# A change to a kernel

A Trainium2 kernel in raw Bass. Each change is traced through the code before it is run; then its result is given, and at the end why.

## The inputs

From the reference program:

~~~python
kernel_name = 'mk_gnn_preln_d1_gnn_r8_5211be'
_drawn_inputs = setup_inputs
def setup_inputs(seed: int=0):
    np.random.seed(seed)
    _w = jnp.asarray
    def _rec_inputs():
        import jax
        import jax.numpy as jnp
        _gk = jax.random.key(seed)
        x = -0.000202 + 1 * jax.random.normal(jax.random.fold_in(_gk, 1), (12500, 64), jnp.float32)
        src = jax.random.randint(jax.random.fold_in(_gk, 2), (400000,), 0, 12500, jnp.int32)
        dst = jax.random.randint(jax.random.fold_in(_gk, 3), (400000,), 0, 12500, jnp.int32)
        _o = jnp.argsort(dst, stable=True)
        src = src[_o]
        dst = dst[_o]
        edge_weight1 = 9.9816e-05 + 0.999782 * jax.random.normal(jax.random.fold_in(_gk, 12), (400000, 1), jnp.float32)
        return (x, src, dst, edge_weight1)
    x, src, dst, edge_weight1 = _rec_inputs()
    def _L0_gnn_setup():
        import jax, jax.numpy as jnp
        import numpy as np
        N = 12500
        E = 156250
        H = 64
        T = 2
        def _gru_cell(inp, h, Wih, bih, Whh, bhh):
            gi = inp @ Wih.T + bih
            gh = h @ Whh.T + bhh
            i_r, i_z, i_n = jnp.split(gi, 3, axis=1)
            h_r, h_z, h_n = jnp.split(gh, 3, axis=1)
            r = jax.nn.sigmoid(i_r + h_r)
            z = jax.nn.sigmoid(i_z + h_z)
            n = jnp.tanh(i_n + r * h_n)
            return (1.0 - z) * n + z * h
        key = jax.random.key(seed)
        ks = jax.random.split(key, 10)
        s = 0.1
        return {'x': jax.random.normal(ks[0], (N, H), dtype=jnp.float32), 'edge_index': jax.random.randint(ks[1], (2, E), 0, N, dtype=jnp.int64), 'edge_attr': jax.random.normal(ks[2], (E, 1), dtype=jnp.float32), 'msg_W': jax.random.normal(ks[3], (T, H, 2 * H + 1), dtype=jnp.float32) * s, 'msg_b': jax.random.normal(ks[4], (T, H), dtype=jnp.float32) * s, 'gru_Wih': jax.random.normal(ks[5], (T, 3 * H, H), dtype=jnp.float32) * s, 'gru_bih': jax.random.normal(ks[6], (T, 3 * H), dtype=jnp.float32) * s, 'gru_Whh': jax.random.normal(ks[7], (T, 3 * H, H), dtype=jnp.float32) * s, 'gru_bhh': jax.random.normal(ks[8], (T, 3 * H), dtype=jnp.float32) * s}
    _L0_gnn_all = _L0_gnn_setup()
    _L0_gnn_in = {k: v for k, v in _L0_gnn_all.items() if k in ('msg_W', 'msg_b', 'gru_Wih', 'gru_bih', 'gru_Whh', 'gru_bhh')}
    del _L0_gnn_all
    return {'x': x, 'src': src, 'dst': dst, 'edge_weight1': edge_weight1, 'L0_gnn_msg_W': _L0_gnn_in['msg_W'], 'L0_gnn_msg_b': _L0_gnn_in['msg_b'], 'L0_gnn_gru_Wih': _L0_gnn_in['gru_Wih'], 'L0_gnn_gru_bih': _L0_gnn_in['gru_bih'], 'L0_gnn_gru_Whh': _L0_gnn_in['gru_Whh'], 'L0_gnn_gru_bhh': _L0_gnn_in['gru_bhh']}
def setup_inputs(seed=0):
    import zlib
    import numpy as np
    out = dict(_drawn_inputs(seed))
    spreads = {}
    factors = {}
    for name, (base, spread) in spreads.items():
        noise = np.random.default_rng([zlib.crc32(name.encode()), seed]).standard_normal(out[name].shape)
        drawn = base * np.exp(spread * noise) if base else spread * noise
        out[name] = jnp.asarray(drawn.astype(out[name].dtype))
    for name, factor in factors.items():
        out[name] = (out[name] * factor).astype(out[name].dtype)
    return out
~~~

## The kernel

This version passes the check below. Parts that the changes do not touch are left out, as marked.

~~~python
from contextlib import ExitStack
import concourse.bass as bass
from concourse import mybir
P = 128
F32 = mybir.dt.float32
F16 = mybir.dt.float16
BF16 = mybir.dt.bfloat16
I32 = mybir.dt.int32
I16 = mybir.dt.int16
U8 = mybir.dt.uint8
ALU = mybir.AluOpType
ACT = mybir.ActivationFunctionType
AX = mybir.AxisListType
EPS = 1e-5
SLOTS = 64
# ... lines 16 to 24 left out
        self.engine, self.sem, self.at = engine, sem, 0
# ... lines 26 to 29 left out
def wait(engine, sem, value):
    if not isinstance(value, int) or value > 0:
        engine.wait_ge(sem, value)
# ... lines 33 to 43 left out
def tiles_per_chunk(tiles, nodes, node_tiles):
    edges = tiles * P
    fits = [k for k in range(1, tiles + 1)
            if tiles % k == 0 and k * P * nodes <= 0.8 * P * edges and k * P <= 0.52 * SLOTS * node_tiles]
# ... lines 48 to 50 left out
def along(t, n):
    return t.rearrange("p (a o) -> p a o", o=1).broadcast_to([t.shape[0], t.shape[1], n])
def across(t, n):
    return t.rearrange("p (o b) -> p o b", o=1).broadcast_to([t.shape[0], n, t.shape[1]])
def build(nc, x, src, dst, attr, msg_W, msg_b, Wih, bih, Whh, bhh, out):
    N, H = x.shape
# ... lines 57 to 61 left out
    ET = E // P
    CT = tiles_per_chunk(ET, N, NT)
    C = ET // CT
    TP = -(-CT // 2)
    RP = min(4, CT // 2)
    R0, R1 = CT // 2 * 2 - 2 * RP, CT // 2 * 2
    NG = -(-RP // 2)
    PIECES = [(p0, p1) for p0, p1 in ((-(-TP * k // 4), -(-TP * (k + 1) // 4)) for k in range(4)) if p1 > p0]
# ... lines 70 to 84 left out
    with ExitStack() as ctx:
# ... lines 86 to 89 left out
        def sb(name, shape, dt=F32, scope=ctx):
            return scope.enter_context(nc.sbuf_tensor(fresh(name), shape, dt))
        def ps(name, shape, dt=F32, scope=ctx):
            return scope.enter_context(nc.psum_tensor(fresh(name), shape, dt))
        def sem(name):
            return ctx.enter_context(nc.semaphore(name))
# ... lines 96 to 108 left out
        parts_dram = [dram(f"parts_dram{b}", [NP, 2 * H], F16) for b in range(2)]
        lanes_dram = dram("lanes_dram", [NT, NQ * QC * SLOTS], F16)
        h = sb("h", [P, NT, HA])
        ident = sb("ident", [P, P])
        earlier = sb("earlier", [P, P])
# ... lines 114 to 119 left out
        ones = sb("ones", [P, P])
        zeros = sb("zeros", [P, HA])
        wmsg = sb("wmsg", [H, ROUNDS, 2 * H + 2])
        wmsg_parts = sb("wmsg_parts", [H, ROUNDS, 2 * H])
        pick = sb("pick", [HA, 2])
        w_sum = sb("w_sum", [P, ROUNDS, G])
        w_node = sb("w_node", [HA, ROUNDS, 4 * H + G])
        iota = sb("iota", [P, P], F16)
        degree = sb("degree", [P, NT])
        at_slot = sb("at_slot", [P, NT, JP], I16)
        src_lane = at_slot[:].bitcast(F16)
        attr_slot = sb("attr_slot", [P, NT, JP])
        rows_now = sb("rows_now", [P, C, 2 * H], F16)
        first = sb("first", [1, C], I32)
        spans = sb("spans", [1, C], I32)
        misfit = sb("misfit", [1, 1], I32)
        padded = sem("padded")
        edges_in = sem("edges_in")
        const = sem("const")
        rows_in = sem("rows_in")
        inputs = sem("inputs")
        cleared = sem("cleared")
        var_ready = sem("var_ready")
        std_ready = sem("std_ready")
        turned = sem("turned")
        gate_w = sem("gate_w")
        biases = sem("biases")
        folded = sem("folded")
        fold_used = sem("fold_used")
        parts_ready = sem("parts_ready")
        dve_own = sem("dve_own")
        high_ready = sem("high_ready")
        rest_ready = sem("rest_ready")
        low_ready = sem("low_ready")
        parts_out = sem("parts_out")
        N_CONST, N_INPUTS, N_BIASES = 9, 16 * (2 + 2 * ROUNDS), 16 * 3 * ROUNDS
        loop_scope = ctx.enter_context(ExitStack())
        attr_e = sb("attr_e", [P, C, 2 * TP], scope=loop_scope)
# ... lines 158 to 164 stand in the diff
        dst_i = sb("dst_i", [P, C, CT], I32, scope=edge_scope)
        prep_scope = ctx.enter_context(ExitStack())
        wih = sb("wih", [H, 3, ROUNDS, H], scope=prep_scope)
        whh = sb("whh", [H, 3, ROUNDS, H], scope=prep_scope)
        wihT = sb("wihT", [H, ROUNDS, G], scope=prep_scope)
        bias = sb("bias", [HA, ROUNDS, 4 * H], scope=prep_scope)
        wide = sb("wide", [P, NT, H], scope=prep_scope)
        total, mean, var, std, newton, rstd = [sb(n, [P, NT], scope=prep_scope)
                                               for n in ("total", "mean", "var", "std", "newton", "rstd")]
        iota_i = sb("iota_i", [P, P], I32, scope=prep_scope)
        ps_a = ps("ps_a", [P, 512], scope=prep_scope)
        ps_b = ps("ps_b", [P, 512], scope=prep_scope)
        with nc.Block() as block:
            @block.sync
            def _(sp):
                with nc.allow_non_contiguous_dma(reason="small weights"):
                    sp.wait_ge(padded, 1)
                    sp.dma_start(h[:, 0:NT - 1, 0:H],
                                 x[0:(NT - 1) * P, :].rearrange("(t p) f -> p t f", p=P)).then_inc(rows_in, 16)
                    sp.dma_start(h[0:TAIL, NT - 1, 0:H], x[(NT - 1) * P:N, :]).then_inc(rows_in, 16)
                    sp.dma_start(dst_i[:], dst.rearrange("(c p t) -> p c t", p=P, t=CT)).then_inc(edges_in, 16)
                    sp.dma_start(src_i[:], src.rearrange("(c p t) -> p c t", p=P, t=CT)).then_inc(edges_in, 16)
                    sp.dma_start(attr_e[:, :, 0:CT], attr.rearrange("(c p t) o -> p c (t o)", p=P, t=CT)).then_inc(edges_in, 16)
                    sp.wait_ge(edges_in, 48)
            @block.gpsimd
            def _(pool):
                nc.gpsimd.memset(h[:, NT - 1, 0:H], 0.0).then_inc(padded, 1)
                nc.gpsimd.iota(lane_no_i[:], pattern=[[0, 1]], base=0, channel_multiplier=1).then_inc(const, 1)
                nc.gpsimd.iota(iota_i[:], pattern=[[1, P]], base=0, channel_multiplier=0).then_inc(const, 1)
                nc.gpsimd.memset(zeros[:], 0.0).then_inc(const, 1)
                nc.gpsimd.memset(ones[:], 1.0).then_inc(const, 1)
                pool.wait_ge(const, 4)
                nc.gpsimd.affine_select(out=ident[:], in_=ones[:], compare_op=ALU.is_equal, fill=0.0, base=0,
                                        pattern=[[-1, P]], channel_multiplier=1).then_inc(const, 1)
                nc.gpsimd.affine_select(out=earlier[:], in_=ones[:], compare_op=ALU.is_gt, fill=0.0, base=0,
                                        pattern=[[-1, P]], channel_multiplier=1).then_inc(const, 1)
                nc.gpsimd.affine_select(out=later[:], in_=ones[:], compare_op=ALU.is_gt, fill=0.0, base=0,
                                        pattern=[[1, P]], channel_multiplier=-1).then_inc(const, 1)
# ... lines 203 to 248 left out
            def _(dve):
                step = Chain(dve, dve_own)
                rows = h[:, :, 0:H]
                def per_row(t):
                    return t[:].rearrange("p (t o) -> p t o", o=1).broadcast_to([P, NT, H])
# ... lines 254 to 261 left out
                step(nc.vector.tensor_reduce(total[:], rows, AX.X, ALU.add))
                step(nc.vector.tensor_scalar(mean[:], total[:], 1.0 / H, None, ALU.mult))
                step(nc.vector.tensor_tensor(rows, rows, per_row(mean), ALU.subtract))
                step(nc.vector.tensor_tensor(wide[:], rows, rows, ALU.mult))
                step(nc.vector.tensor_reduce(total[:], wide[:], AX.X, ALU.add))
                nc.vector.tensor_scalar(var[:], total[:], 1.0 / H, EPS, ALU.mult, ALU.add).then_inc(var_ready, 1)
                dve.wait_ge(std_ready, 1)
                step(nc.vector.reciprocal(newton[:], std[:]))
                step(nc.vector.tensor_tensor(newton[:], newton[:], var[:], ALU.mult))
                step(nc.vector.tensor_tensor(newton[:], newton[:], std[:], ALU.add))
                step(nc.vector.tensor_scalar(newton[:], newton[:], 0.5, None, ALU.mult))
                step(nc.vector.reciprocal(rstd[:], newton[:]))
                step(nc.vector.tensor_tensor(rows, rows, per_row(rstd), ALU.mult))
# ... lines 275 to 277 left out
                nc.vector.tensor_scalar(wmsg_parts[:, :, H:2 * H], wmsg[:, :, 0:H], 1.0 / LO, None,
                                        ALU.mult).then_inc(parts_ready, 1)
                dve.wait_ge(gate_w, 3 * ROUNDS)
                dve.wait_ge(biases, N_BIASES)
                for r in range(ROUNDS):
                    step(nc.vector.tensor_tensor(w_node[:, r, 0:4 * H], w_node[:, r, 0:4 * H], bias[:, r, :], ALU.add))
                    dve.wait_ge(folded, r + 1)
                    nc.vector.tensor_copy(w_sum[:, r, :], ps_a[:, 0:G]).then_inc(fold_used, 1)
                    nc.vector.scalar_tensor_tensor(out=w_node[:, r, 0:G], in0=ps_b[0:HA, 0:G], scalar=pick[:, 0:1],
                                                   in1=w_node[:, r, 0:G], op0=ALU.mult, op1=ALU.add).then_inc(fold_used, 1)
                    nc.vector.tensor_scalar(w_node[:, r, 4 * H:4 * H + G], ps_b[0:HA, 0:G], pick[:, 1:2], None,
                                            ALU.mult).then_inc(fold_used, 1)
        prep_scope.close()
        part_i = sb("part_i", [P, C, CT], I32, scope=edge_scope)
        lane_f = sb("lane_f", [P, C, CT], scope=edge_scope)
        CE = C + C % 2
        tile_T = sb("tile_T", [P, CT, CE], F16, scope=edge_scope)
        twins_T = (lane_f[:].rearrange("p c t -> p (c t)").bitcast(F16)[:, 0:CT * CE]
                   .rearrange("p (t c) -> p t c", t=CT))
        alike = sb("alike", [P, CT, CE], F16, scope=edge_scope)
# ... lines 298 to 306 left out
        with nc.Block() as block:
# ... lines 308 to 321 left out
                sp.wait_ge(parts_out, 16)
            @block.tensor
            def _(te):
                te.wait_ge(firstf_ready, 1)
                nc.tensor.matmul(ps_first[:, 0:C], ones[0:1, :], firstf[:], start=True, stop=True).then_inc(first_ps, 1)
            @block.vector
            def _(dve):
                step = Chain(dve, dve_edges)
                dve.wait_ge(edges_in, 48)
                step(nc.vector.tensor_copy(firstf[:], dst_i[0:1, :, 0]))
                step(nc.vector.tensor_scalar(firstf[:], firstf[:], float(NP - P), 0.0, ALU.min, ALU.max))
                nc.vector.tensor_copy(first[:], firstf[:]).then_inc(firstf_ready, 1)
                dve.wait_ge(firstf_ready, 1)
                step(nc.vector.tensor_scalar(lastf[:], firstf[:], float(2 * P - 1), None, ALU.add))
                step(nc.vector.tensor_copy(spans[:], lastf[:]))
                step(nc.vector.tensor_scalar(spans[:], spans[:], 7, None, ALU.arith_shift_right))
                dve.wait_ge(first_ps, 1)
                step(nc.vector.tensor_copy(first_all[:], ps_first[:, 0:C]))
                step(nc.vector.tensor_copy(lane_f[:], dst_i[:]))
                step(nc.vector.tensor_tensor(lane_f[:], lane_f[:], along(first_all[:], CT), ALU.subtract))
                step(nc.vector.tensor_reduce(stray[:, 0:1], lane_f[:], AX.XY, ALU.max))
                step(nc.vector.tensor_reduce(stray[:, 1:2], lane_f[:], AX.XY, ALU.min))
                step(nc.vector.tensor_scalar(part_i[:], src_i[:], P - 1, None, ALU.bitwise_and))
                if CT % 2:
                    step(nc.vector.memset(code[:, :, CT:], 0.0))
                    step(nc.vector.memset(attr_e[:, :, CT:], 0.0))
                    step(nc.vector.memset(tile_e[:, :, CT:], -1.0))
                step(nc.vector.tensor_scalar(lane_f[:], lane_f[:], 1.0, None, ALU.add))
                step(nc.vector.tensor_copy(code[:, :, 0:CT], part_i[:]))
                step(nc.vector.scalar_tensor_tensor(out=code[:, :, 0:CT], in0=code[:, :, 0:CT], scalar=float(P),
                                                    in1=lane_f[:], op0=ALU.mult, op1=ALU.add))
                step(nc.vector.tensor_scalar(part_i[:], src_i[:], 7, None, ALU.arith_shift_right))
                if C % 2:
                    step(nc.vector.memset(tile_T[:, :, C:], 0.0))
                step(nc.vector.tensor_copy(tile_T[:, :, 0:C], part_i[:].rearrange("p c t -> p t c")))
                step(nc.vector.tensor_copy(tile_e[:, :, 0:CT], part_i[:]))
                step(nc.vector.memset(twins_T, 0.0))
                for d in range(1, CT):
# ... lines 360 to 366 stand in the diff
        edge_scope.close()
        iota_tiles = sb("iota_tiles", [P, NT, 2], F16, scope=loop_scope)
        iota_slots = sb("iota_slots", [P, SLOTS, 2], F16, scope=loop_scope)
        below_big = sb("below_big", [P, 1], scope=loop_scope)
        lift = sb("lift", [P, P], F16, scope=loop_scope)
        unit16 = sb("unit16", [P, P], F16, scope=loop_scope)
        before16 = sb("before16", [P, P], F16, scope=loop_scope)
        pair = range(2)
        onehot = [sb(f"onehot{b}", [P, TP, NT, 2], F16, scope=loop_scope) for b in pair]
        slot1 = [sb(f"slot1{b}", [P, TP, SLOTS, 2], F16, scope=loop_scope) for b in pair]
# ... lines 377 to 383 stand in the diff
        ps_count_bank = [ps(f"ps_count{b}", [P, 512], scope=loop_scope) for b in pair]
        ps_slots_bank = [ps(f"ps_slots{b}", [P, 512], scope=loop_scope) for b in pair]
        ps_check = ps("ps_check", [P, 512], scope=loop_scope)
        ps_before = [t[:, 0:NT] for t in ps_before_bank]
        ps_count = [t[:, 0:4 * NT].rearrange("p (t s) -> p t s", t=4) for t in ps_count_bank]
        ps_slots = [t[:, 0:NT] for t in ps_slots_bank]
        mats = sem("mats")
        onehot_ready = sem("onehot_ready")
        onehot32_ready = sem("onehot32_ready")
        before_ps = sem("before_ps")
        before_ready = sem("before_ready")
        count_ps = sem("count_ps")
        top_ready = sem("top_ready")
        top_act = sem("top_act")
        rank_ready = sem("rank_ready")
        slot_ready = sem("slot_ready")
        made = sem("made")
        last_codes = sem("last_codes")
# ... lines 402 to 408 stand in the diff
            return (placed_vals[b][:, 2 * p0:2 * p1, v, :].rearrange("p (g k) s -> p g k s", k=2),
                    slot1[b][:, p0:p1, :, :].rearrange("p g s k -> p g k s"),
                    values[:, bass.ds(c, 1), 2 * p0:2 * p1].rearrange("p (o s) (g k) -> p (o g) k s", s=1, k=2)
                    .broadcast_to([P, p1 - p0, 2, SLOTS]))
        def more_after(c):
            return not (isinstance(c, int) and c == C - 1)
        def group(g):
            return range(R0 // 2 + 2 * g, min(R0 // 2 + 2 * g + 2, R1 // 2))
        with nc.Block() as block:
            @block.sync
            def _(sp):
                with sp.Fori(0, C) as c:
                    at = sp.value_load(first[0:1, bass.ds(c, 1)], min_val=0, max_val=NP - P)
                    sp.dma_start(rows_now[:, bass.ds(c, 1), :].rearrange("p o f -> p (o f)"),
                                 parts_dram[0][bass.ds(at, P), :]).then_inc(windows_in, 16)
                sp.wait_ge(windows_in, 16 * C)
            @block.tensor
            def _(te):
                te.wait_ge(mats, 4)
                def place(c, b):
                    te.wait_ge(onehot32_ready, c + 1)
                    wait(te, slots_kept, 2 * (c - 1))
                    for n, (p0, p1) in enumerate(PIECES):
                        if n < len(PIECES) - 1:
                            te.wait_ge(placed_ready, BY_POOL * c + 2 * n + 2)
                        else:
                            te.wait_ge(placed_ready, BY_POOL * (c + 1))
                            te.wait_ge(last_codes, c + 1)
                        for t in range(2 * p0, min(2 * p1, CT)):
                            last = nc.tensor.matmul(ps_slots[b][:], placed_vals[b][:, t, :, :].rearrange("p v s -> p (v s)"),
                                                    onehot32[b][:, t // 2, t % 2, :], start=(t == 0), stop=(t == CT - 1))
                    last.then_inc(slots_ps, 1)
# ... lines 441 to 446 stand in the diff
                    last.then_inc(before_ps, 1)
                count_lanes(0, 0)
                def body(c, b, half):
                    te.wait_ge(before_ready, c + 1)
                    for g in range(NG):
                        wait(te, top_act, c * NG + g - 1)
                        n = len(group(g)) * 2
                        out = ps_count[(b * NG + g) % 2][:, 0:n, :]
                        nc.tensor.matmul(out, unit16[:], across(lanes_before[b][:], n), start=True, stop=False)
                        nc.tensor.matmul(out, lift[:], onehot[b][:, group(g)[0]:group(g)[-1] + 1, :, :]
                                         .rearrange("p g s k -> p g k s"), start=False, stop=True).then_inc(count_ps, 1)
                    if more_after(c):
                        count_lanes(c + 1, 1 - b)
                    if past(c, 1):
                        place(c - 1, 1 - b)
                in_pairs(te, C - 1, body)
                body(C - 1, (C - 1) % 2, (C - 1) // 2)
                place(C - 1, (C - 1) % 2)
            @block.scalar
            def _(act):
                def keep(c, b, half):
                    act.wait_ge(slots_ps, c + 1)
                    lanes = slice(b * SLOTS, b * SLOTS + SLOTS)
                    plain(nc.scalar.activation(at_slot[lanes, :, bass.ds(half, 1)].rearrange("p s o -> p (s o)"),
                                               ps_slots[b][0:SLOTS, :], ACT.Copy)).then_inc(slots_kept, 1)
                    plain(nc.scalar.activation(attr_slot[lanes, :, bass.ds(half, 1)].rearrange("p s o -> p (s o)"),
                                               ps_slots[b][SLOTS:2 * SLOTS, :], ACT.Copy)).then_inc(slots_kept, 1)
                act.wait_ge(mats, 4)
# ... lines 475 to 481 stand in the diff
                    wait(act, rank_ready, c - 1)
                    for g in range(NG):
                        act.wait_ge(count_ps, c * NG + g + 1)
                        wait(act, top_act, c * NG)
                        for k in range(2 * len(group(g))):
                            t = 2 * group(g)[0] + k
                            last = nc.scalar.activation(ps_count[(b * NG + g) % 2][:, k, :], ps_count[(b * NG + g) % 2][:, k, :], ACT.Relu,
                                                        bias=below_big[:, 0:1], accum_out=top[b][:, t:t + 1])
                        last.then_inc(top_act, 1)
                    if more_after(c):
                        take_before(c + 1, 1 - b)
                    wait(act, slots_ps, c - 1)
                    nc.scalar.activation(onehot32[b][:], onehot[b][:].rearrange("p g s k -> p g k s"),
                                         ACT.Copy).then_inc(onehot32_ready, 1)
                    if past(c, 1):
                        keep(c - 1, 1 - b, half - 1 + b)
                in_pairs(act, C - 1, body)
                body(C - 1, (C - 1) % 2, (C - 1) // 2)
                keep(C - 1, (C - 1) % 2, (C - 1) // 2)
            @block.gpsimd
            def _(pool):
                def body(c, b, half):
                    pool.wait_ge(slot_ready, c + 1)
                    wait(pool, slots_ps, c - 1)
                    for p0, p1 in PIECES:
                        if p1 < TP:
                            plain(nc.gpsimd.tensor_tensor(*product(c, b, p0, p1, 0), ALU.mult)).then_inc(placed_ready, 1)
                        plain(nc.gpsimd.tensor_tensor(*product(c, b, p0, p1, 1), ALU.mult)).then_inc(placed_ready, 1)
                in_pairs(pool, C, body)
            @block.vector
            def _(dve):
                nc.vector.tensor_scalar(lift[:], ident[:], BIG, None, ALU.mult).then_inc(mats, 1)
# ... lines 514 to 524 stand in the diff
                    wait(dve, onehot32_ready, c - 1)
                    nc.vector.tensor_tensor(onehot[b][:],
                                            iota_tiles[:].rearrange("p (o s) k -> p o s k", o=1).broadcast_to([P, TP, NT, 2]),
                                            tile_e[:, bass.ds(c, 1), :].rearrange("p (o s) (g k) -> p (o g) s k", s=1, k=2)
                                            .broadcast_to([P, TP, NT, 2]), ALU.is_equal).then_inc(onehot_ready, 1)
                def ranks(c, b):
                    dve.wait_ge(onehot_ready, c + 1)
# ... lines 532 to 557 stand in the diff
                        hot(c + 1, 1 - b)
                    ranks(c, b)
# ... lines 560 to 566 stand in the diff
        over = sb("over", [3, 4], scope=loop_scope)
        dve_check = sem("dve_check")
        over_ready = sem("over_ready")
        over_ps = sem("over_ps")
        with nc.Block() as block:
            @block.tensor
            def _(te):
                te.wait_ge(check_ready, 1)
                nc.tensor.transpose(ps_check[0:3, 0:P], check[:], ident[:]).then_inc(check_ps, 1)
                te.wait_ge(over_ready, 1)
                nc.tensor.matmul(ps_check[0:1, P:P + 1], over[:, 3:4], ones[0:3, 0:1], start=True, stop=True).then_inc(over_ps, 1)
# ... lines 578 to 584 stand in the diff
                dve.wait_ge(check_ps, 1)
                step(nc.vector.tensor_reduce(over[:, 2:3], ps_check[0:3, 0:P], AX.X, ALU.max))
                nc.vector.tensor_scalar(over[:, 3:4], over[:, 2:3], 0.0, None, ALU.is_gt).then_inc(over_ready, 1)
                dve.wait_ge(over_ps, 1)
                step(nc.vector.tensor_scalar(misfit[:], ps_check[0:1, P:P + 1], 1.0, None, ALU.min))
        loop_scope.close()
        windows_scope = ctx.enter_context(ExitStack())
        rows_next = sb("rows_next", [P, C, 2 * H], F16, scope=windows_scope)
        rows_of = (rows_now, rows_next)
        slot_scope = windows_scope.enter_context(ExitStack())
        dst_i16 = sb("dst_i16", [P, NT, JP], I16, scope=slot_scope)
        src_i16 = sb("src_i16", [P, NT, JP], I16, scope=slot_scope)
        dst_lane = sb("dst_lane", [P, J, NT], scope=slot_scope)
        lanes_T = [sb(f"lanes_T{b}", [NT, UJ * P], F16, scope=slot_scope) for b in pair]
        ps_lanes = [ps(f"ps_lanes{b}", [P, UJ * P], scope=slot_scope) for b in pair]
        unpacked = sem("unpacked")
        lanes_ps = sem("lanes_ps")
        lanes_ready = sem("lanes_ready")
        lanes_out = [sem(f"lanes_out{b}") for b in pair]
        dve_unpack = sem("dve_unpack")
        with nc.Block() as block:
            @block.vector
            def _(dve):
                step = Chain(dve, dve_unpack)
                step(nc.vector.tensor_scalar(at_slot[:], at_slot[:], -1.0, None, ALU.add))
                step(nc.vector.tensor_scalar(dst_i16[:].bitcast(I32), at_slot[:].bitcast(I32), (P - 1) * 0x10001, None,
                                             ALU.bitwise_and))
                nc.vector.tensor_copy(dst_lane[:], dst_i16[:, :, 0:J].rearrange("p s j -> p j s")).then_inc(unpacked, 1)
                step(nc.vector.tensor_scalar(src_i16[:].bitcast(I32), at_slot[:].bitcast(I32), 7, 0x1ff * 0x10001,
                                             ALU.arith_shift_right, ALU.bitwise_and))
                step(nc.vector.tensor_copy(src_lane, src_i16[:]))
            @block.tensor
            def _(te):
                te.wait_ge(unpacked, 1)
                for u in range(NU):
                    wait(te, lanes_ready, u - 1)
                    for k, j in enumerate(pairs_of(u)):
                        last = nc.tensor.transpose(ps_lanes[u % 2][0:NT, k * P:(k + 1) * P], dst_lane[:, j, :], ident[:])
                    last.then_inc(lanes_ps, 1)
# ... lines 624 to 631 left out
            def _(sp):
# ... lines 633 to 636 left out
                for b in pair:
# ... lines 638 to 647 left out
        def sums_round(r, scope):
            hcur, sumT, hT, gi, rz, tn, cand = gru_buffers(scope)
            lanes = [sb(f"lanes{q}", [P, QC * SLOTS], F16, scope=scope) for q in range(NQ)]
            dst1 = [sb(f"dst1{q}", [P, QC * SLOTS], F16, scope=scope) for q in range(NQ)]
            src1 = [sb(f"src1{q}", [P, UQ, P, UJ], F16, scope=scope) for q in range(NQ)]
            rows = [sb(f"rows{b}", [P, UJ, 2 * H], F16, scope=scope) for b in range(4)]
            x_rows = attr_slot[:].rearrange("p s j -> p (s j)")[:, 0:NT * H].rearrange("p (t f) -> p t f", t=NT)
            out_rows = [sb(f"out_rows{b}", [P, H], scope=scope) for b in range(2)]
            new_parts = [sb(f"new_parts{b}", [P, 2 * H], F16, scope=scope) for b in range(2)]
# ... lines 657 to 660 left out
            iota_units = sb("iota_units", [P, P, UJ], F16, scope=scope)
            nothing = sb("nothing", [P, P], F16, scope=scope)
# ... lines 663 to 682 left out
            def fetch_lanes(engine, s):
                for q in range(NQ):
                    wait(engine, dst1_ready, (s - 1) * NQ + q + 1)
                    n = min((q + 1) * QC, 2 * J) - q * QC
                    plain(engine.dma_start(lanes[q][:, 0:n * SLOTS],
                                           lanes_dram[bass.ds(s, 1), q * QC * SLOTS:(q * QC + n) * SLOTS]
                                           .broadcast_to([P, n * SLOTS]))).then_inc(lanes_in[q], 16)
            def done_with(s, q):
                return (s - 1) * NU + units_of(q)[-1] + 1
            with nc.Block() as block:
                @only(block.sync, TENSOR_PATH)
                def _(sp):
# ... lines 695 to 704 left out
                    with sp.Fori(0, C) as c:
                        at = sp.value_load(first[0:1, bass.ds(c, 1)], min_val=0, max_val=NP - P)
                        span = sp.value_load(spans[0:1, bass.ds(c, 1)], min_val=1, max_val=NT)
                        sp.wait_ge(new_stored, 16 * span)
                        sp.dma_start(rows_of[(r + 1) % 2][:, bass.ds(c, 1), :].rearrange("p o f -> p (o f)"),
                                     parts_dram[(r + 1) % 2][bass.ds(at, P), :]).then_inc(next_in, 16)
                    sp.wait_ge(next_in, 16 * C)
                @only(block.gpsimd, TENSOR_PATH)
                def _(pool):
                    def put_out(k, b, half, n=P):
                        pool.wait_ge(h_new, k + 1)
                        wait(pool, out_stored, 16 * k)
                        plain(nc.gpsimd.tensor_tensor(out_rows[b][0:n, :], x_rows[0:n, bass.ds(k, 1), :].rearrange("p o f -> p (o f)"),
                                                      h[0:n, bass.ds(k, 1), 0:H].rearrange("p o f -> p (o f)"),
                                                      ALU.add)).then_inc(out_ready, 1)
                        pool.wait_ge(out_ready, k + 1)
                        plain(pool.dma_start(out[bass.ds(k * P, n), :], out_rows[b][0:n, :])).then_inc(out_stored, 16)
# ... lines 722 to 727 left out
                    def split_attr(s, b):
# ... lines 729 to 731 left out
                        plain(nc.gpsimd.tensor_copy(attr_left[b][:], attr_slot[:, bass.ds(s, 1), 0:J]
# ... lines 733 to 744 left out
                    def store_rows(k, b):
                        pool.wait_ge(h_new, k + 1)
                        wait(pool, new_stored, 16 * k)
                        now = h[:, bass.ds(k, 1), 0:H].rearrange("p o f -> p (o f)")
# ... lines 749 to 753 left out
                        plain(nc.gpsimd.tensor_scalar(new_parts[b][:, H:2 * H], new_rest[:], LO, None, ALU.mult)).then_inc(new_low, 1)
                        pool.wait_ge(new_low, k + 1)
                        plain(pool.dma_start(parts_dram[(r + 1) % 2][bass.ds(k * P, P), :], new_parts[b][:])).then_inc(new_stored, 16)
# ... lines 757 to 769 left out
                def _(te):
                    def gather(s, u):
# ... lines 772 to 775 left out
                        for k, j in enumerate(pairs_of(u)):
                            for half in range(2):
                                c = 2 * j + half
                                if c < C:
                                    last = nc.tensor.matmul(
                                        ps_rows[u % 4][half * SLOTS:(half + 1) * SLOTS, k * 2 * H:(k + 1) * 2 * H],
                                        dst1[q][:, (c - q * QC) * SLOTS:(c - q * QC + 1) * SLOTS], rows_of[r % 2][:, c, :],
# ... lines 783 to 834 left out
                def _(act):
                    def take(s, u):
# ... lines 837 to 840 left out
                        if u == NU - 1 and C % 2:
                            if n > 1:
                                nc.scalar.activation(rows[u % 4][:, 0:n - 1, :], cut(ps_rows[u % 4][:])[:, 0:n - 1, :], ACT.Copy)
                            nc.scalar.activation(rows[u % 4][0:SLOTS, n - 1, :], cut(ps_rows[u % 4][:])[0:SLOTS, n - 1, :],
# ... lines 845 to 885 left out
                def _(dve):
                    def one_hots(s, q):
# ... lines 888 to 890 left out
                        nc.vector.tensor_scalar(dst1[q][:, 0:n * SLOTS], lanes[q][:, 0:n * SLOTS], lane_no[:, 0:1], None,
# ... lines 892 to 894 left out
                        nc.vector.tensor_tensor(src1[q][:, 0:len(units)],
                                                iota_units[:].rearrange("p (o l) k -> p o l k", o=1)
                                                .broadcast_to([P, len(units), P, UJ]),
                                                src_lane[:, bass.ds(s, 1), units[0] * UJ:(units[-1] + 1) * UJ]
                                                .rearrange("p (o l) (u k) -> p (o u) l k", l=1, k=UJ)
                                                .broadcast_to([P, len(units), P, UJ]),
                                                ALU.is_equal).then_inc(src1_ready, 1)
                    def current(k, b):
                        if r == 0:
                            dve.wait_ge(sums4_ready, k + 1)
                            plain(nc.vector.tensor_reduce(h[:, bass.ds(k, 1), H:H + 1],
                                                          sums4[b][:, 0:3].rearrange("p (o f) -> p o f", o=1),
                                                          AX.X, ALU.add)).then_inc(attr_sum, 1)
                            plain(nc.vector.tensor_copy(degree[:, bass.ds(k, 1)], sums4[b][:, 3:4])).then_inc(attr_sum, 1)
                            dve.wait_ge(attr_sum, 2 * k + 2)
                        wait(dve, turned, k - 1)
                        plain(nc.vector.tensor_copy(hcur[b][:].rearrange("p (o f) -> p o f", o=1),
                                                    h[:, bass.ds(k, 1), :])).then_inc(cur_ready, 1)
                    def gate_inputs(k, b):
# ... lines 914 to 916 left out
                        nc.vector.scalar_tensor_tensor(out=gi[b][:], in0=ps_gates[:, 4 * H:4 * H + G],
                                                       scalar=degree[:, bass.ds(k, 1)], in1=gi[b][:],
                                                       op0=ALU.mult, op1=ALU.add).then_inc(gi_ready, 1)
                    def tanh_inputs(k, b):
                        dve.wait_ge(rz_ready, k + 1)
                        nc.vector.tensor_tensor(tn[b][:], rz[b][:, 0:H], ps_gates[:, G:4 * H], ALU.mult).then_inc(tn_half, 1)
                        dve.wait_ge(tn_half, k + 1)
                        nc.vector.tensor_tensor(tn[b][:], tn[b][:], gi[b][:, 2 * H:G], ALU.add).then_inc(tn_ready, 1)
                    def mix(k, b):
# ... lines 926 to 928 left out
                        nc.vector.tensor_tensor(tn[b][:], tn[b][:], rz[b][:, H:2 * H], ALU.mult).then_inc(mixed, 1)
                        dve.wait_ge(mixed, 2 * k + 2)
                        nc.vector.tensor_tensor(h[:, bass.ds(k, 1), 0:H], tn[b][:].rearrange("p (o f) -> p o f", o=1),
                                                cand[b][:].rearrange("p (o f) -> p o f", o=1), ALU.add).then_inc(h_new, 1)
# ... lines 933 to 960 left out
        def general_round(r, scope):
# ... lines 962 to 969 left out
            before = sb("before", [P, HA], scope=scope)
            after = sb("after", [P, HA], scope=scope)
# ... lines 972 to 993 left out
            with nc.Block() as block:
                @only(block.sync, GENERAL_PATH)
                def _(sp):
                    with nc.allow_non_contiguous_dma(reason="rows of nodes"):
# ... lines 998 to 1001 left out
                        sp.dma_start(sums_dram.rearrange("(t p) f -> p t f", p=P),
                                     zeros[:].rearrange("p (o f) -> p o f", o=1).broadcast_to([P, NT, HA])).then_inc(stored, 16)
                    sp.wait_ge(stored, 32)
                @only(block.gpsimd, GENERAL_PATH)
                def _(pool):
                    pool.wait_ge(stored, 32)
                    last_node = pool.to_reg(N - 1)
                    def body(i):
                        pool.wait_ge(now_ready, 3 * i + 3)
                        nc.gpsimd.indirect_dma_start(
                            out=payload[:, 0:H], out_offset=None, in_=h_dram,
                            in_offset=bass.IndirectOffsetOnAxis(ap=dst_now[:], axis=0)).wait_op(stored, 32, 'sem-ge').then_inc(h_got, 16)
                        wait(pool, put_done, 16 * i)
                        nc.gpsimd.indirect_dma_start(
                            out=before[:], out_offset=None, in_=sums_dram,
                            in_offset=bass.IndirectOffsetOnAxis(ap=src_now[:], axis=0)).wait_op(stored, 32, 'sem-ge').then_inc(before_got, 16)
                        pool.wait_ge(put_ready, i + 1)
                        pool.wait_ge(after_ready, i + 1)
                        nc.gpsimd.indirect_dma_start(
                            out=sums_dram, out_offset=bass.IndirectOffsetOnAxis(ap=put_at[:], axis=0),
# ... lines 1022 to 1027 left out
                def _(te):
                    def body(i):
                        te.wait_ge(now_ready, 3 * i + 3)
                        nc.tensor.transpose(ps_a[:, 0:P], srcf[:].broadcast_to([P, P]), ident[:]).then_inc(srcT_ready, 1)
# ... lines 1032 to 1038 left out
                def _(dve):
                    dve.wait_ge(edges_in, 48)
                    nc.vector.memset(payload[:, HA - 1:HA], 1.0)
                    def body(i):
                        wait(dve, put_done, 16 * i)
                        nc.vector.tensor_copy(dst_now[:], dst_sb[:, bass.ds(i, 1)]).then_inc(now_ready, 1)
                        nc.vector.tensor_copy(src_now[:], src_sb[:, bass.ds(i, 1)])
                        nc.vector.tensor_copy(payload[:, H:H + 1], attr_sb[:, bass.ds(i, 1)]).then_inc(now_ready, 1)
                        nc.vector.tensor_copy(srcf[:], src_sb[:, bass.ds(i, 1)]).then_inc(now_ready, 1)
# ... lines 1048 to 1051 left out
                        nc.vector.tensor_tensor(dup[:], same[:], earlier[:], ALU.mult).then_inc(dve_edge, 1)
                        dve.wait_ge(dve_edge, N_OWN * i + 2)
                        nc.vector.tensor_reduce(ndup[:], dup[:], AX.X, ALU.add).then_inc(dve_edge, 1)
                        dve.wait_ge(dve_edge, N_OWN * i + 3)
                        nc.vector.tensor_scalar(ndup[:], ndup[:], 1.0, SKIP, ALU.min, ALU.mult).then_inc(dve_edge, 1)
                        dve.wait_ge(dve_edge, N_OWN * i + 4)
                        nc.vector.tensor_tensor(putf[:], ndup[:], srcf[:], ALU.add).then_inc(dve_edge, 1)
# ... lines 1059 to 1062 left out
                        nc.vector.tensor_tensor(after[:], before[:], ps_b[:, 0:HA], ALU.add).then_inc(after_ready, 1)
# ... lines 1064 to 1078 left out
            with nc.Block() as block:
                @only(block.sync, GENERAL_PATH)
                def _(sp):
                    def body(k, b, half):
                        wait(sp, h_new, 2 * half)
                        sp.dma_start(sums[b][:], sums_dram[bass.ds(k * P, P), :]).then_inc(sums_got[b], 16)
# ... lines 1085 to 1111 left out
                def _(dve):
                    def body(k, b, half):
                        own = lambda n: 5 * k + n
                        dve.wait_ge(sums_got[b], 16 * half + 16)
                        nc.vector.tensor_copy(h[:, bass.ds(k, 1), H:H + 1],
                                              sums[b][:, H:H + 1].rearrange("p (o f) -> p o f", o=1)).then_inc(dve_gru, 1)
                        dve.wait_ge(dve_gru, own(1))
                        nc.vector.tensor_copy(hcur[b][:].rearrange("p (o f) -> p o f", o=1),
                                              h[:, bass.ds(k, 1), :]).then_inc(cur_ready, 1)
# ... lines 1121 to 1123 left out
                        nc.vector.scalar_tensor_tensor(out=gi[b][:], in0=ps_gates[b][:, 4 * H:4 * H + G],
                                                       scalar=sums[b][:, H + 1:HA], in1=gi[b][:],
                                                       op0=ALU.mult, op1=ALU.add).then_inc(gi_ready, 1)
                        dve.wait_ge(gi_ready, k + 1)
                        dve.wait_ge(rz_ready, k + 1)
                        nc.vector.tensor_tensor(tn[b][:], rz[b][:, 0:H], ps_gates[b][:, G:4 * H], ALU.mult).then_inc(dve_gru, 1)
                        dve.wait_ge(dve_gru, own(3))
                        nc.vector.tensor_tensor(tn[b][:], tn[b][:], gi[b][:, 2 * H:G], ALU.add).then_inc(tn_ready, 1)
# ... lines 1132 to 1135 left out
                        nc.vector.tensor_tensor(tn[b][:], tn[b][:], rz[b][:, H:2 * H], ALU.mult).then_inc(dve_gru, 1)
                        dve.wait_ge(dve_gru, own(5))
                        nc.vector.tensor_tensor(h[:, bass.ds(k, 1), 0:H], tn[b][:].rearrange("p (o f) -> p o f", o=1),
                                                cand[b][:].rearrange("p (o f) -> p o f", o=1), ALU.add).then_inc(h_new, 1)
# ... lines 1140 to 1151 left out
        with nc.Block() as block:
# ... lines 1153 to 1162 left out
            def _(dve):
                dve.wait_ge(x_again, 32)
                nc.vector.tensor_tensor(wide[:, 0:NT - 1, :], wide[:, 0:NT - 1, :], h[:, 0:NT - 1, 0:H], ALU.add).then_inc(added, 1)
                nc.vector.tensor_tensor(wide[0:TAIL, NT - 1, :], wide[0:TAIL, NT - 1, :], h[0:TAIL, NT - 1, 0:H],
                                        ALU.add).then_inc(added, 1)
# ... lines 1168 to 1184 left out
~~~

## The check

Each version is built for the chip and then run in the instruction-level simulator with its race detector on. The run must end, and the outputs must be finite and agree with the reference within bounds. A version can fail by a data race, a semaphore race, a deadlock, NaN or inf, wrong values, a read of memory that it has not written, or a refusal by the build. The simulator fills memory that was never written with NaN and refuses most reads of bytes that still belong to an earlier tile.

## Change 1, to the kernel above

~~~diff
--- before.py
+++ after.py
@@ -158,7 +158,6 @@
         code = sb("code", [P, C, 2 * TP], scope=loop_scope)
         tile_e = sb("tile_e", [P, C, 2 * TP], F16, scope=loop_scope)
         twins = sb("twins", [P, C, CT], U8, scope=loop_scope)
-        worst = sb("worst", [P, CT], scope=loop_scope)
         stray = sb("stray", [P, 2], scope=loop_scope)
         edge_scope = ctx.enter_context(ExitStack())
         src_i = sb("src_i", [P, C, CT], I32, scope=edge_scope)
@@ -360,7 +359,6 @@
                     step(nc.vector.tensor_tensor(alike[:, d:, :], tile_T[:, d:, :], tile_T[:, 0:CT - d, :], ALU.is_equal))
                     step(nc.vector.tensor_tensor(twins_T[:, d:, :], twins_T[:, d:, :], alike[:, d:, :], ALU.add))
                 step(nc.vector.tensor_copy(twins[:], twins_T[:, :, 0:C].rearrange("p t c -> p c t")))
-                step(nc.vector.memset(worst[:], 0.0))
                 step(nc.vector.memset(at_slot[:], 0))
                 dve.wait_ge(low_ready, 1)
                 step(nc.vector.memset(attr_slot[:], 0.0))
@@ -377,7 +375,7 @@
         onehot32 = [sb(f"onehot32{b}", [P, TP, 2, NT], scope=loop_scope) for b in pair]
         lanes_before = [sb(f"lanes_before{b}", [P, NT], F16, scope=loop_scope) for b in pair]
         top = [sb(f"top{b}", [P, CT], scope=loop_scope) for b in pair]
-        rank = [sb(f"rank{b}", [P, 2 * TP], F16, scope=loop_scope) for b in pair]
+        rank_all = tile_e
         placed_vals = [sb(f"placed_vals{b}", [P, 2 * TP, 2, SLOTS], scope=loop_scope) for b in pair]
         unused = sb("unused", [P, CT - (R1 - R0), NT], BF16, scope=loop_scope)
         ps_before_bank = [ps(f"ps_before{b}", [P, 512], scope=loop_scope) for b in pair]
@@ -402,7 +400,6 @@
         placed_ready = sem("placed_ready")
         slots_ps = sem("slots_ps")
         slots_kept = sem("slots_kept")
-        worst_ready = sem("worst_ready")
         windows_in = sem("windows_in")
         def product(c, b, p0, p1, v):
             values = (code, attr_e)[v]
@@ -441,6 +438,7 @@
                 def count_lanes(c, b):
                     te.wait_ge(onehot_ready, c + 1)
                     wait(te, before_ready, c - 1)
+                    wait(te, top_ready, c - 1)
                     for t in range(CT):
                         last = nc.tensor.matmul(ps_before[b], before16[:], onehot[b][:, t // 2, :, t % 2],
                                                 start=(t == 0), stop=(t == CT - 1))
@@ -475,7 +473,6 @@
                 def take_before(c, b):
                     act.wait_ge(before_ps, c + 1)
                     wait(act, count_ps, (c - 1) * NG)
-                    wait(act, top_ready, c - 1)
                     nc.scalar.activation(lanes_before[b][:], ps_before[b], ACT.Copy).then_inc(before_ready, 1)
                 take_before(0, 0)
                 def body(c, b, half):
@@ -514,11 +511,9 @@
                 nc.vector.tensor_copy(unit16[:], ident[:]).then_inc(mats, 1)
                 nc.vector.tensor_copy(before16[:], later[:]).then_inc(mats, 1)
                 nc.vector.memset(below_big[:], -BIG).then_inc(mats, 1)
-                nc.vector.memset(rank[0][:], -1.0).then_inc(made, 1)
-                nc.vector.memset(rank[1][:], -1.0).then_inc(made, 1)
                 nc.vector.tensor_copy(iota_slots[:], along(iota[:, 0:SLOTS], 2)).then_inc(made, 1)
                 nc.vector.tensor_copy(iota_tiles[:], along(iota[:, 0:NT], 2)).then_inc(made, 1)
-                dve.wait_ge(made, 4)
+                dve.wait_ge(made, 2)
                 def hot(c, b):
                     wait(dve, count_ps, (c - 1) * NG)
                     wait(dve, top_ready, c - 1)
@@ -532,26 +527,25 @@
                     dve.wait_ge(before_ready, c + 1)
                     for k, t in enumerate(t for t in range(CT) if not R0 <= t < R1):
                         last = nc.vector.scalar_tensor_tensor(out=unused[:, k, :], in0=onehot[b][:, t // 2, :, t % 2],
-                                                              scalar=1.0, in1=lanes_before[b][:], op0=ALU.mult,
+                                                              scalar=1.0, in1=ps_before[b], op0=ALU.mult,
                                                               op1=ALU.mult, accum_out=top[b][:, t:t + 1])
                     last.then_inc(top_ready, 1)
                 def slots(c, b):
                     dve.wait_ge(top_ready, c + 1)
                     dve.wait_ge(top_act, (c + 1) * NG)
                     wait(dve, slot_ready, c - 1)
-                    nc.vector.tensor_tensor(rank[b][:, 0:CT], top[b][:], twins[:, bass.ds(c, 1), :].rearrange("p o t -> p (o t)"),
-                                            ALU.add).then_inc(rank_ready, 1)
+                    nc.vector.tensor_tensor(rank_all[:, bass.ds(c, 1), 0:CT], top[b][:].rearrange("p (o t) -> p o t", o=1),
+                                            twins[:, bass.ds(c, 1), :], ALU.add).then_inc(rank_ready, 1)
                     dve.wait_ge(rank_ready, c + 1)
                     wait(dve, placed_ready, BY_POOL * (c - 1))
                     nc.vector.tensor_tensor(slot1[b][:],
                                             iota_slots[:].rearrange("p (o s) k -> p o s k", o=1).broadcast_to([P, TP, SLOTS, 2]),
-                                            rank[b][:].rearrange("p (g s k) -> p g s k", s=1, k=2).broadcast_to([P, TP, SLOTS, 2]),
+                                            rank_all[:, bass.ds(c, 1), :].rearrange("p (o s) (g k) -> p (o g) s k", s=1, k=2)
+                                            .broadcast_to([P, TP, SLOTS, 2]),
                                             ALU.is_equal).then_inc(slot_ready, 1)
                     dve.wait_ge(slot_ready, c + 1)
                     wait(dve, slots_ps, c - 1)
                     nc.vector.tensor_tensor(*product(c, b, *PIECES[-1], 0), ALU.mult).then_inc(last_codes, 1)
-                    wait(dve, worst_ready, c)
-                    nc.vector.tensor_tensor(worst[:], worst[:], rank[b][:, 0:CT], ALU.max).then_inc(worst_ready, 1)
                 hot(0, 0)
                 def body(c, b, half):
                     if more_after(c):
@@ -560,7 +554,7 @@
                     slots(c, b)
                 in_pairs(dve, C - 1, body)
                 body(C - 1, (C - 1) % 2, (C - 1) // 2)
-                dve.wait_ge(worst_ready, C)
+                dve.wait_ge(rank_ready, C)
         check_ready = sem("check_ready")
         check_ps = sem("check_ps")
         check = sb("check", [P, 3], scope=loop_scope)
@@ -578,7 +572,7 @@
             @block.vector
             def _(dve):
                 step = Chain(dve, dve_check)
-                step(nc.vector.tensor_reduce(check[:, 0:1], worst[:], AX.X, ALU.max))
+                step(nc.vector.tensor_reduce(check[:, 0:1], rank_all[:], AX.XY, ALU.max))
                 step(nc.vector.tensor_scalar(check[:, 0:1], check[:, 0:1], float(SLOTS - 1), None, ALU.subtract))
                 step(nc.vector.tensor_scalar(check[:, 1:2], stray[:, 0:1], float(P - 1), None, ALU.subtract))
                 nc.vector.tensor_scalar(check[:, 2:3], stray[:, 1:2], -1.0, None, ALU.mult).then_inc(check_ready, 1)
~~~

### Trace

1. The hunks in order.
   - Hunk 1: drops SBUF buffer `worst` [P, CT].
   - Hunk 2: drops the memset of `worst` in the edge block.
   - Hunk 3: replaces the two `rank` buffers by the alias `rank_all = tile_e`, F16 [P, C, 2*TP].
   - Hunk 4: drops semaphore `worst_ready`.
   - Hunk 5: adds `wait(te, top_ready, c - 1)` to `count_lanes`, before the writes of `ps_before[b]`.
   - Hunk 6: drops ACT's `top_ready` wait in `take_before`.
   - Hunk 7: drops two memsets of `rank`; the `made` count goes from 4 to 2.
   - Hunk 8: `ranks` reads `ps_before[b]` (PSUM) in place of `lanes_before[b]`; `slots` writes and reads `rank_all[:, c]`; the `worst` update goes.
   - Hunk 9: the last wait becomes `rank_ready >= C`.
   - Hunk 10: the check reduces `rank_all` over XY.

2. Sizes. ET = 400000/128 = 3125, whose divisors are 1, 5, 25, 125 and so on. The two conditions give k <= 25.6 and k*128 <= 0.52*64*98 = 3261, so CT = 25 and C = 125. TP = 13, RP = 4, R0 = 16, R1 = 24, NG = 2, and `PIECES` are (0,4), (4,7), (7,10), (10,13). The padded column of `tile_e` is index 25.

3. Hunks 1, 2 and 4: does any printed line still name the dropped buffer or semaphore? The memset, the `ALU.max` update, its two waits and the reduction are all removed or replaced. In the edge block `step` is a Chain that counts its own instructions, and the two memsets that remain after the removed one are still stepped. `Chain` is mostly left out, but no printed constant counts `dve_edges`. Memory shrinks, so no space sum is needed.

4. Hunk 3: who writes the padding that `rank` used to hold as -1? With CT = 25 the edge block runs `step(nc.vector.memset(tile_e[:, :, CT:], -1.0))`. The rank write covers only `0:CT`, so column 25 stays -1. `iota_slots` holds 0..63, so `is_equal` gives 0 at the padding, as the old memset of -1.0 did. This closes.

5. Is `tile_e[:, c]` still needed as a tile number when the rank overwrites it? Its only reader in the loop is `hot(c, b)`, which increments `onehot_ready`. On DVE the order is `hot(0)`, then body(0): `hot(1)`, `ranks(0)`, `slots(0)`. `ranks(c)` executes `dve.wait_ge(onehot_ready, c + 1)` before `slots(c)` writes row c. For c = 0 that means `hot(0)` is complete; for c = 60, `hot(60)` is complete at value 61; for c = 124 the value is 125. `hot(c + 1)` touches another row. `product` reads `code` and `attr_e`, not `tile_e`. No overwrite happens too early.

6. Rank write to `slot1`: `rank_ready` is incremented by the write and `dve.wait_ge(rank_ready, c + 1)` stands before the read. Shapes: the output is [P, 1, 25], `top[b]` rearranged is [P, 1, 25], `twins` is [P, 1, 25]. The read view of row c has 26 elements, giving [P, 13, 1, 2], broadcast to [P, 13, 64, 2]; it is the same form as the one in `hot`. The rank dtype is F16 as before.

7. Hunk 8, the operand: `scalar_tensor_tensor` takes `in0` from SBUF F16 and `in1` from PSUM F32. The Trainium skill on PSUM allows VectorE at most one tensor input from PSUM; here it is one, and the other output forms are unchanged. `ps_before[b]` is `t[:, 0:NT]`, [P, 98], matching the one-hot slice. The value read is the fp32 source of the copy in `lanes_before`, so the count does not get worse. The `unused` output and the accumulator in `top` are as before.

8. Is `ps_before[b]` complete and free of collision when DVE reads it? The Trainium skill says two engines on one bank and quadrant collide, reads against reads included. TE writes it and increments `before_ps`; ACT waits `before_ps >= c + 1`, reads it, and that activation increments `before_ready`; DVE waits `before_ready >= c + 1`. ACT's read has therefore finished before DVE's begins, and TE's writes before that. The other buffer of the pair is a separate [P, 512] fp32 allocation, which is a full 2 KiB bank.

9. Can TE overwrite the bank while DVE still reads? Chunk c + 2 uses the same buffer. `count_lanes(c + 2)` waits `before_ready >= c + 1` and now `top_ready >= c + 1`. `ranks(c)` increments `top_ready` once, on the last of its 17 instructions (t = 0..15 and 24). DVE is a strict FIFO by the Trainium skill, and `slots` already depends on that one increment for all 17 columns. First trips: `count_lanes(0)` and `count_lanes(1)` have values -1 and 0, with banks that this Block has not touched before; `count_lanes(2)` waits for 1, after `ranks(0)`. At the last, `count_lanes(124)` waits for 123, after `ranks(122)`. ACT's next read of the same bank follows `before_ps` of that later chunk, hence also follows DVE's read.

10. Does the added TE wait form a cycle? `count_lanes(c + 1)` needs `top_ready >= c`, from `ranks(c - 1)`. It already needs `onehot_ready >= c + 2`, from `hot(c + 1)`, which DVE issues after `ranks(c - 1)` and after `slots(c - 1)`. `ranks(c - 1)` itself needs `before_ready >= c`, whose matmuls TE issued two calls earlier. The new wait asks for nothing later than an existing one. No cycle.

11. Hunk 6: what did ACT's removed wait protect? `lanes_before[b]` had two readers, DVE and TE. DVE no longer reads it. TE's matmul with `unit16` is covered by `wait(act, count_ps, (c - 1) * NG)`: `take_before(2)` waits for count 2, both groups of chunk 0; `take_before(124)` waits for 246, chunks 0..122. For `top[b]`, ACT's accumulator writes are kept behind `wait(act, rank_ready, c - 1)`, which is unchanged and still incremented by the instruction that reads `top[b]`.

12. What did the removed `worst_ready` wait order? It held DVE at the end of `slots(c)` until the previous update was complete, and so the previous `product` on `slot1`. The new write of `slot1[b]` at chunk c must follow the `last_codes` product of chunk c - 2. `hot(c)` is issued after that product, and `ranks(c)` waits for `onehot_ready >= c + 1`, an increment by a later DVE instruction than the product. Pool's reads of `slot1[b]` are covered by `placed_ready`, and TE's reads of `placed_vals` by `slots_ps`. The order survives.

13. Hunk 7: `made` gets two increments, from `iota_slots` and `iota_tiles`, and DVE waits for 2. No other printed wait uses `made`; TE and ACT wait on `mats >= 4`, whose four increments remain.

14. Hunks 9 and 10: `rank_ready` gets one increment per chunk, 124 from `in_pairs(dve, C - 1, body)` and one from the last body, so 125 is reached. The body of `in_pairs` is left out; its calls are unchanged. After that wait the reduction reads [P, 125, 26]. Would leftover tile numbers up to 97 fake a misfit above 63? Every row 0..124 has columns 0..24 overwritten by ranks, and column 25 is -1. The maximum equals the old running maximum, except that its floor of 0 goes, which does not alter a test against 63. AX.XY on a three-axis operand matches the `stray` reductions.

15. Weighing. The riskiest new access is DVE's read of `ps_before[b]`, shared with ACT and TE; `dve.wait_ge(before_ready, c + 1)` closes it in front and `wait(te, top_ready, c - 1)` closes it behind. The reuse of `tile_e` is closed by `onehot_ready` and the -1 padding. No fault was found, so the forecast is a pass.

Verdict before the run: it passes the check (chance of passing: 92 in 100).

### Result

The version passed the check. It also gave the right result on a Trainium2 chip.

## Why change 1 passed

A near version failed with a data race:

~~~text
PsumBankConflict: PSUM bank conflict (core 0): Activation READ(ps_before0) and the earlier DVE READ(ps_before0) both use PSUM bank 0, partitions 0-31, and nothing orders them: the earlier instruction is DVE instruction #123 and engine Activation is only synchronized with DVE instructions through #110.
[cut]
~~~

From that version to this one:

~~~diff
--- before.py
+++ after.py
@@ -525,5 +525,5 @@
                 def ranks(c, b):
                     dve.wait_ge(onehot_ready, c + 1)
-                    dve.wait_ge(before_ps, c + 1)
+                    dve.wait_ge(before_ready, c + 1)
                     for k, t in enumerate(t for t in range(CT) if not R0 <= t < R1):
                         last = nc.vector.scalar_tensor_tensor(out=unused[:, k, :], in0=onehot[b][:, t // 2, :, t % 2],
~~~

The riskiest new access is `in1=ps_before[b]` in `ranks`. VectorE now reads a PSUM bank that ScalarE also reads in `take_before`. The Trainium skill's PSUM page states the deciding rule: two engines may not touch one bank and quadrant at once, reads against reads included.

`dve.wait_ge(before_ready, c + 1)` keeps them apart. ACT's copy to `lanes_before[b]` carries that increment, so VectorE starts only after the ACT read completes, and ACT itself waited on `before_ps` for the matmuls.

The near version differs only in waiting on `before_ps` there. TensorE's increment frees both readers together, and the message names exactly `Activation READ(ps_before0)` against `DVE READ(ps_before0)`, with Activation synchronized through #110 and the read at #123. The pair is likely of one chunk, since later chunks are ordered by the new TensorE wait. In the passing kernel before the change VectorE read `lanes_before[b]` in SBUF, so only ACT read the bank.

Behind the read, `wait(te, top_ready, c - 1)` in `count_lanes` stops TensorE from refilling the bank before `ranks(c - 2)` has finished. No run of a version without that wait is shown. The chip run of this version was also correct.

The trace in hindsight. The forecast was right. Step 8 decided it: it followed `before_ps` to ACT and `before_ready` to VectorE, and named the read-against-read rule that the near version broke. Step 9 closed the refill of the bank, with `count_lanes(2)` waiting for 1 and `count_lanes(124)` for 123, both of which recount correctly.



Step 2 relies on left-out lines for `NT` and the choice of `CT`, and step 14 on the left-out body of `in_pairs`; steps 3 and 13 search only the printed lines. The result shows that reusing `tile_e` causes no race for this input. It does not settle the check's maximum over its rows: a maximum falsely above 63 would set `misfit`, which presumably selects `GENERAL_PATH`, and that path can also give right values.

To carry over. When a change makes a second engine read a PSUM bank and quadrant directly instead of an SBUF copy, check that one reader's wait follows the other reader's completion, not only the writer's, and that the next write there waits for the new reader.
